# Image block: GELU mixing, strip filtering, window products, batch normalisation

A Trainium2 kernel in raw Bass, and a series of changes to it. Each change is traced through the code, then its result is given.

Each image group stays in the SBUF tensor `X` while five engines work through nine stages per group. The PE writes products and transposes into the eight PSUM banks, ACT applies GELU and copies, the DVE adds results back into `X` and measures moments, and Pool computes coefficients and some elementwise work. Buffers such as `strip`, `patch` and `qb` have a few slots each; a semaphore made by `rsem` starts at its ring size through `start_rings`, so `slot(n)` waits until a slot is free and `after(n)` waits until item n is done. `stage_end` drains each engine and joins all five on `s_stage`. The last part computes batch moments over both groups and writes the normalised, leaky output.

## The inputs

The reference program's inputs, by name, type and shape:

~~~text
x: float32 [8, 128, 128, 32]
L0_conv_w1: float32 [32, 4]
L0_conv_wg: float32 [4, 32, 32]
L0_conv_w2: float32 [32, 4]
L1_conv_kernel: float32 [4, 4]
L2_conv_W_qk: float32 [288, 32]
L2_conv_b_qk: float32 [288]
L2_conv_temperature: float32 [4]
L3_conv_W1: float32 [32, 9]
L3_conv_b1: float32 [9]
L3_conv_gamma: float32 [32]
L3_conv_beta: float32 [32]
~~~

## The kernel

This version passes the check below. Parts that the changes do not touch are left out, as marked.

~~~python
import numpy as np
import concourse.bass as bass
from concourse import mybir
from contextlib import ExitStack
P = 128
B, H, W, C = 8, 128, 128, 32
G = P // C
NS = B // G
PIX = W * H
MULTI = 4
HEADS, WS = 4, 8
CK = C // HEADS
NWIN = W // WS
N = WS * WS
TAPS = 4
PW, PH = 16, 8
OW = PW - TAPS + 1
OH = PH + TAPS - 1
STRIPS = -(-W // OW)
LAST_W = W - OW * (STRIPS - 1)
QUARTERS, QP = 4, 4
QH = QP * PH
COLS = 96
K9 = 9
BANK = 512
CHUNK = 4 * BANK
RING = 2
DEEP = 4
ROWS = 8
GN_EPS, BN_EPS, LEAKY = 1e-5, 1e-3, 0.3
FIELDS = [
# ... lines 32 to 40 left out
NCONST = _n
def build(nc, x, consts, choose, out):
    fp32 = mybir.dt.float32
    ALU = mybir.AluOpType
    ACT = mybir.ActivationFunctionType
    ds = bass.ds
    ctx = ExitStack()
    with ctx:
        def sb(name, cols):
            return ctx.enter_context(nc.sbuf_tensor(name, [P, cols], fp32))
        def sem(name):
            return ctx.enter_context(nc.semaphore(name))
        X = sb("X", NS * PIX)
        cst = sb("cst", NCONST)
        ST = sb("ST", NS * 4 * H)
        MW = NWIN * NWIN * (C + 1)
# ... lines 57 to 65 left out
        ps = ctx.enter_context(nc.psum_tensor("ps", [P, 8, BANK], fp32))
# ... lines 67 to 69 left out
        def c(name, rows=slice(0, P)):
            a, n = AT[name]
            return cst[rows, a:a + n]
# ... lines 73 to 78 left out
        def columns(s, w):
            return X5[:, ds(s * 4, 4), ds(w, 1), :].rearrange("p b o h -> p (b o) h")
        def rows4(v):
            return v.rearrange("p (b h) -> p b h", b=4)
        def part(at, shape):
            n = int(np.prod(shape))
            v = work[:, at:at + n]
            names = "abcdef"[:len(shape)]
            pat = "p (" + " ".join(names) + ") -> p " + " ".join(names)
            return v.rearrange(pat, **{k: s for k, s in zip(names[1:], shape[1:])}), at + n
        LOADS, LW = 4, 8
# ... lines 90 to 111 left out
        ring_sems = {}
        def rsem(name, owner, ring=RING):
            s = sem(name)
            ring_sems.setdefault(owner, []).append((s, ring))
            return s
        def after(n, ring=RING):
            return n + 1 + ring
        def slot(n):
            return n + 1
        s_const = sem("consts_loaded")
# ... lines 122 to 128 left out
        s_inst = sem("bank_measured")
        s_bank = sem("bank_copied")
        s_aggr = sem("moments_ready")
        s_pool = sem("pool_step")
        s_y = sem("y_ready")
        s_zp = sem("z_projected")
        s_zs = rsem("z_ready", "act")
        s_x1 = rsem("z_added", "dve")
        s_strip = sem("strip_ready")
        s_next = rsem("next_strip_ready", "pool")
        s_zero = sem("buffers_zeroed")
        s_zero0 = sem("first_buffer_zeroed")
        s_pt = sem("patches_transposed")
        s_pc = rsem("patches_copied", "act", DEEP)
        s_cv = rsem("pair_filtered", "pe", 2 * DEEP)
        s_x2 = rsem("pair_added", "dve", 2 * RING)
        s_xn = sem("windows_normalised")
        s_wt = sem("windows_projected")
        s_xw = rsem("xw_ready", "act")
        s_kh = rsem("kh_ready", "dve")
        s_m = rsem("m_summed", "pe")
        s_mc = rsem("m_copied", "act")
        s_sp = sem("sums_projected")
        s_qb = sem("query_bias_ready")
        s_xb = rsem("query_bias_added", "dve", 1)
        s_xg = rsem("query_bias_added_second", "pool", 1)
        s_mh = sem("mh_ready")
        s_r = sem("r_summed")
        s_rc = rsem("r_copied", "act")
        s_xt = rsem("r_transposed", "pe")
        s_x3 = rsem("x3_written", "dve")
        s_xc = sem("x3n_ready")
        s_tp = rsem("t_projected", "pe", DEEP)
        s_td = rsem("t_stored", "dve", DEEP)
        s_sm = sem("s_summed")
        s_ss = sem("s_stored")
        s_sel = sem("sel_loaded")
        s_sc = sem("s_spread")
        s_v = rsem("v_ready", "dve", DEEP)
        s_g = sem("bn_step")
        s_fc = sem("out_s_spread")
# ... lines 170 to 176 left out
        STAGES = 9
        UNITS = PIX // CHUNK * MULTI
        ENG = 5
        def alone(eng):
            eng.sem_inc(s_passed, 1)
        def stage_end(eng, s, k):
            eng.drain().then_inc(s_stage, 1)
            eng.wait_ge(s_stage, s * (STAGES * ENG) + (k + 1) * ENG)
            alone(eng)
        def start_rings(eng, owner):
            for s, ring in ring_sems.get(owner, []):
                eng.sem_inc(s, ring)
        def spread_s(s, n, bank):
            return nc.tensor.matmul(ps[:, bank, :], sel[:, n, :], ST[:, ds(s * (4 * H), 4 * H)], start=True, stop=True)
        def norm_strip(eng, done, s, t, u, lo, hi):
            eng.tensor_scalar(strip[:, u, :, lo:hi].rearrange("p h w -> p w h"),
                              X3[:, ds(s * W + t * OW + (lo - 1), hi - lo), :], rstd, nmr,
                              ALU.mult, ALU.add).then_inc(done, 1)
        block = ctx.enter_context(nc.Block())
        @block.sync
        def _(sp):
            def load(s, n, u):
                sp.dma_start(stage[:, u, :, :],
                             x[s * G:s * G + G, :, ds(n * LW, LW), :].rearrange("g h w c -> h g (w c)")
                             ).then_inc(s_load[u], 16)
            sp.dma_start(ident, consts[:, 0:P]).then_inc(s_ident, 16)
            for u in range(LOADS):
                load(0, u, u)
            sp.dma_start(cst[:, P:NCONST], consts[:, P:NCONST]).then_inc(s_const, 16)
            for s in range(NS):
                with sp.Fori(1, W // LW // LOADS) as i:
                    for u in range(LOADS):
                        sp.wait_ge(s_lined, i * 4 + (s * 16 + u - 3))
                        alone(sp)
                        load(s, i * LOADS + u, u)
                for k in range(STAGES):
                    if k == 5:
                        sp.dma_start(sel[:, :, :], choose[:, :, :]).then_inc(s_sel, 16)
                    if k == 7 and s + 1 < NS:
                        for u in range(LOADS):
                            load(s + 1, u, u)
                    sp.drain().then_inc(s_stage, 1)
                    sp.wait_ge(s_stage, s * (STAGES * ENG) + (k + 1) * ENG)
            with sp.Fori(0, NS) as s:
                with sp.Fori(0, 4) as i:
                    for u in range(RING):
                        sp.wait_ge(s_fe, after(s * 32 + i * 8 + (4 * u + 3), DEEP))
                        for g in range(G):
                            o = out.rearrange("i h (b w) c -> h i b (w c)", b=4)
                            o = o[:, ds(s * G + g, 1), :, ds(i * (8 * C) + 4 * C * u, 4 * C)].rearrange("h a b w -> h (a b) w")
                            sp.dma_start(o, ob[:, u, g, :, :, :].rearrange("p b w c -> p b (w c)")).then_inc(s_out[u], 16)
            for u in range(RING):
                sp.wait_ge(s_out[u], NS * 4 * 64 + 64)
        @block.tensor
        def _(pe):
# ... lines 232 to 235 left out
            with pe.Fori(0, NS) as s:
# ... lines 237 to 246 left out
                with pe.Fori(0, PIX // CHUNK) as i:
                    for m in range(MULTI):
                        k = s * UNITS + i * MULTI + m
                        pe.wait_ge(s_y, k + 1)
                        pe.wait_ge(s_zs, slot(k))
                        for b in range(4):
                            last = pe.matmul(ps[:, 4 * (m % 2) + b, :], wg[:, m, :], yb[:, m, b * BANK:(b + 1) * BANK],
                                             start=True, stop=True)
                        last.then_inc(s_zp, 1)
                stage_end(pe, s, 1)
                def to_patches(t, u, q):
                    nn = (s * STRIPS + t) * QUARTERS + q
                    if q == 0:
                        pe.wait_ge(s_next, s * (STRIPS - 2) + t + 1)
                        if u == 1:
                            pe.wait_ge(s_strip, s * 2 + 2)
                    pe.wait_ge(s_pc, slot(nn))
                    for k in range(QP):
                        rows = strip[:, u, q * QH + k * PH:q * QH + (k + 1) * PH, :]
                        last = pe.transpose(ps[:, q, k * P:k * P + P], rows.rearrange("p h w -> p (h w)"), ident)
                    last.then_inc(s_pt, 1)
                def filtered(t, q):
                    nn = (s * STRIPS + t) * QUARTERS + q
                    pe.wait_ge(s_pc, after(nn, DEEP))
                    for par in range(2):
                        pe.wait_ge(s_x2, slot(nn * 2 + par))
                        for k in range(par, QP, 2):
                            last = pe.matmul(ps[:, DEEP + 2 * (q % 2) + par, k // 2 * (OW * OH):(k // 2 + 1) * (OW * OH)],
                                             patch[:, q, k, :], c("fir"), start=True, stop=True)
                        last.then_inc(s_cv, 1)
                def two_strips(t, last=False):
                    for u in range(2):
                        for q in range(QUARTERS):
                            t1, q1 = u + (q + 1) // QUARTERS, (q + 1) % QUARTERS
                            if not (last and t1 == 2):
                                to_patches(t + t1, t1 % 2, q1)
                            filtered(t + u, q)
                pe.wait_ge(s_strip, s * 2 + 1)
                to_patches(0, 0, 0)
                with pe.Fori(0, STRIPS // 2 - 1) as i:
                    two_strips(i * 2)
                two_strips(STRIPS - 2, last=True)
                stage_end(pe, s, 2)
                def project(w1, n, xu, hf):
                    nn = s * 32 + n
                    if hf == 0:
                        pe.wait_ge(s_xn, s * 16 + w1 + 1)
                    pe.wait_ge(s_xw, slot(nn))
                    pe.wait_ge(s_kh, slot(nn))
                    for what, bank in ((ident, 0), (c("wk"), 2)):
                        for pp in range(4):
                            h1 = 2 * (4 * hf + pp)
                            px = xn[:, xu, h1:h1 + 2, :, :].rearrange("p h j i -> p (h j i)")
                            o = ps[:, bank + hf, pp * P:pp * P + P]
# ... lines 301 to 305 left out
                def m_sum(n, u):
                    nn = s * 32 + n
                    pe.wait_ge(s_xw, after(nn))
                    pe.wait_ge(s_kh, after(nn))
                    pe.wait_ge(s_mc, slot(nn))
                    for pp in range(4):
                        for g in range(G):
                            last = pe.matmul(ps[C * g:C * g + C, 4 + u, pp * P:pp * P + P],
                                             xw[:, u, pp, C * g:C * g + C], kh[:, u, pp, g, :],
                                             start=True, stop=True)
                    last.then_inc(s_m, 1)
# ... lines 317 to 330 left out
                m_sum(31, 1)
                pe.wait_ge(s_mc, after(s * 32 + 31))
                pe.matmul(ps[:, 6, 0:NWIN * NWIN], c("wk"), mall[:, :, :, C:C + 1].rearrange("p a b o -> p (a b o)"),
                          start=True, stop=True).then_inc(s_sp, 1)
                stage_end(pe, s, 3)
                def r_sum(w1, n, mu, hf):
                    nn = s * 32 + n
                    if hf == 0:
                        pe.wait_ge(s_mh, s * 16 + w1 + 1)
                    pe.wait_ge(s_rc, slot(nn))
                    for hp in range(2):
                        for hd in range(HEADS):
                            mvg = mh[:, mu, 8 * hf + hp:8 * hf + hp + 7:2, :, hd * CK:hd * CK + CK]
                            o = ps[N * hp:N * hp + N, hf, :].rearrange("p (q g d) -> p q g d", q=4, g=G)
                            last = pe.matmul(o[:, :, :, hd * CK:hd * CK + CK], wq[:, hd, :], mvg,
                                             start=(hd == 0), stop=(hd == HEADS - 1))
                    last.then_inc(s_r, 1)
                def r_back(n, u):
                    nn = s * 32 + n
                    pe.wait_ge(s_rc, after(nn))
                    pe.wait_ge(s_x3, slot(nn))
                    for q in range(4):
                        last = pe.transpose(ps[:, 2 + u, q * P:q * P + P], rs[:, u, q, :], ident)
                    last.then_inc(s_xt, 1)
# ... lines 355 to 370 left out
                with pe.Fori(0, 8) as i:
                    for u in range(DEEP):
                        nn = s * 32 + i * DEEP + u
                        pe.wait_ge(s_xc, nn + 1)
                        pe.wait_ge(s_td, slot(nn))
                        for w in range(4):
                            last = pe.matmul(ps[:, u, w * COLS:w * COLS + COLS], xc[:, u, w * H:w * H + H], c("w9"),
# ... lines 378 to 391 left out
                for n in range(32):
                    pe.wait_ge(s_v, slot(s * 32 + n))
                    spread_s(s, n, n % DEEP).then_inc(s_sc, 1)
                stage_end(pe, s, 7)
                stage_end(pe, s, 8)
            pe.wait_ge(s_g, 2)
            pe.matmul(ps[:, DEEP, 0:NS], c("mean8"), bns[:, 0:2], start=True, stop=True).then_inc(s_g, 1)
            pe.wait_ge(s_g, 7)
            pe.matmul(ps[:, DEEP + 1, 0:NS], c("mean8"), bns[:, 4:6], start=True, stop=True).then_inc(s_g, 1)
            with pe.Fori(0, NS) as s:
                def out_s(n):
                    pe.wait_ge(s_fv, slot(s * 32 + n))
                    spread_s(s, n, n % DEEP).then_inc(s_fc, 1)
                def out_t(n):
                    nn = s * 32 + n
                    pe.wait_ge(s_fo, nn + 1)
                    pe.wait_ge(s_fe, slot(nn))
                    for w in range(4):
                        last = pe.transpose(ps[:, DEEP + n % DEEP, w * P:w * P + P], row[:, n % ROWS, w * H:w * H + H],
                                            ident)
                    last.then_inc(s_ft, 1)
# ... lines 413 to 419 left out
        def _(act):
# ... lines 421 to 425 left out
            with act.Fori(0, NS) as s:
# ... lines 427 to 433 left out
                def gelu_y(i, m):
                    act.activation(yb[:, m, :], X[:, ds(s * PIX + i * CHUNK, CHUNK)], ACT.Gelu,
                                   scale=l0s[:, m:m + 1], bias=l0s[:, MULTI + m:MULTI + m + 1]).then_inc(s_y, 1)
                def gelu_z(i, m):
                    k = s * UNITS + i * MULTI + m
                    act.wait_ge(s_zp, k + 1)
                    act.wait_ge(s_x1, slot(k))
                    act.activation(zb[:, m % 2, :], ps[:, 4 * (m % 2):4 * (m % 2) + 4, :].rearrange("p a b -> p (a b)"),
                                   ACT.Gelu).then_inc(s_zs, 1)
# ... lines 443 to 453 left out
                with act.Fori(0, STRIPS) as t:
                    for q in range(QUARTERS):
                        nn = (s * STRIPS + t) * QUARTERS + q
                        act.wait_ge(s_pt, nn + 1)
                        act.wait_ge(s_cv, slot(nn * 2 + 1))
                        act.activation(patch[:, q, :, :].rearrange("p a b -> p (a b)"), ps[:, q, :], ACT.Copy
                                       ).then_inc(s_pc, 1)
                stage_end(act, s, 2)
                def copy_xw(n, u):
                    nn = s * 32 + n
                    act.wait_ge(s_wt, nn + 1)
                    act.wait_ge(s_m, slot(nn))
                    act.activation(xw[:, u, :, :].rearrange("p a b -> p (a b)"), ps[:, u, :], ACT.Copy
                                   ).then_inc(s_xw, 1)
                def copy_m(n, u):
                    nn = s * 32 + n
                    act.wait_ge(s_m, after(nn))
                    src = ps[:, 4 + u, :].rearrange("p (a b) -> p a b", b=N)[:, :, 0:C + 1]
                    dst = work[:, ds(n * (8 * (C + 1)), 8 * (C + 1))].rearrange("p (a b) -> p a b", b=C + 1)
                    act.activation(dst, src, ACT.Copy).then_inc(s_mc, 1)
# ... lines 474 to 482 left out
                def spread_m(w1, u):
                    act.wait_ge(s_r, s * 32 + w1 * 2 + 2)
                    for g in range(G):
                        src = work[C * g:C * g + C, ds(w1 * (NWIN * (C + 1)), NWIN * (C + 1))
                                   ].rearrange("p (a b) -> p a b", b=C + 1)[:, :, 0:C]
                        last = act.activation(mh[C * g:C * g + C, u, :, g, :], src, ACT.Copy)
                    last.then_inc(s_mh, 1)
                def copy_r(n, u):
                    nn = s * 32 + n
                    act.wait_ge(s_r, after(nn) + RING)
                    act.wait_ge(s_xt, slot(nn))
                    act.activation(rs[:, u, :, :].rearrange("p a b -> p (a b)"), ps[:, u, :], ACT.Copy
                                   ).then_inc(s_rc, 1)
# ... lines 496 to 508 left out
                with act.Fori(0, 8) as i:
                    for u in range(DEEP):
                        nn = s * 32 + i * DEEP + u
                        act.wait_ge(s_tp, slot(nn))
                        act.activation(xc[:, u, :], X[:, ds(s * PIX + i * (DEEP * BANK) + u * BANK, BANK)], ACT.Identity,
                                       scale=rstd, bias=nmr).then_inc(s_xc, 1)
                for k in range(5, STAGES):
                    stage_end(act, s, k)
            for s in range(NS):
                def norm(n, u):
                    act.wait_ge(s_fv, after(s * 32 + n, DEEP))
                    act.activation(row[:, u, :], row[:, u, :], ACT.Identity, scale=bns[:, 12 + s:13 + s],
                                   bias=bns[:, 15:16]).then_inc(s_fy, 1)
                def lay(n, j, k, i):
                    act.wait_ge(s_ft, after(s * 32 + n, ROWS))
                    if j == 0:
                        act.wait_ge(s_out[k], s * 256 + i * 64 + 64)
                    o = ob[:, k, :, :, j, :].rearrange("p g b c -> p b g c")
                    act.activation(o, ps[:, DEEP + j, :].rearrange("p (b g c) -> p b g c", b=4, g=G), ACT.Copy
                                   ).then_inc(s_fe, 1)
                LEAD = 4
# ... lines 530 to 540 left out
        def _(dve):
            start_rings(dve, "dve")
            with dve.Fori(0, NS) as s:
                def measure(i, u):
                    for b in range(2 * u, 2 * u + 2):
                        dve.wait_ge(s_in, after(s * 32 + i * 8 + b) + RING)
                        dve.bn_stats(stats[:, ds(i * 48 + 6 * b, 6)], ps[:, b, :]).then_inc(s_inst, 1)
                def moments(n):
                    dve.drain()
                    dve.bn_aggr(mv[:, :], stats[:, 0:6 * n]).then_inc(s_aggr, 1)
# ... lines 551 to 561 left out
                with dve.Fori(0, PIX // CHUNK) as i:
                    x_in = X[:, ds(s * PIX + i * CHUNK, CHUNK)]
                    for m in range(MULTI):
                        k = s * UNITS + i * MULTI + m
                        dve.wait_ge(s_zs, after(k))
                        dve.wait_ge(s_x1, slot(k) + 1)
                        dve.scalar_tensor_tensor(acc if m < MULTI - 1 else x_in, zb[:, m % 2, :],
                                                 c("w2")[:, m:m + 1], acc if m else x_in, ALU.mult, ALU.add
                                                 ).then_inc(s_x1, 1)
                    dve.wait_ge(s_x1, after(k))
                    alone(dve)
                    for b in range(4):
                        dve.bn_stats(stats[:, ds(i * 24 + 6 * b, 6)], X[:, ds(s * PIX + i * CHUNK + b * BANK, BANK)])
                moments(32)
                stage_end(dve, s, 1)
                def add_quarter(t, q, ow):
                    nn = ((s * STRIPS + t) * QUARTERS + q) * 2
                    for par in range(2):
                        dve.wait_ge(s_cv, after(nn + par, 2 * DEEP))
                        dve.wait_ge(s_x2, after(nn + par - 1, 2 * RING))
                        src = ps[:, DEEP + 2 * (q % 2) + par, 0:2 * OW * OH].rearrange("p (k w h) -> p w k h", k=2, h=OH)
                        top = q * QH + par * PH - 2
                        parts = ((0, 2),)
                        if top < 0 or top + 2 * PH + OH > H:
                            parts = ((0, 1), (1, 2))
                        for a, b in parts:
                            h0 = top + a * 2 * PH
                            if b - a == 2:
                                v = X3[:, ds(s * W + t * OW, ow), h0:h0 + 4 * PH]
                                v = v.rearrange("p w (k h) -> p w k h", k=2)[:, :, :, 0:OH]
                                add = src[:, 0:ow]
                            else:
                                lo, n = max(0, -h0), min(OH, H - h0)
                                v = X3[:, ds(s * W + t * OW, ow), h0 + lo:h0 + n]
                                add = src[:, 0:ow, a, lo:n]
                            last = dve.tensor_tensor(v, v, add, ALU.add)
                        last.then_inc(s_x2, 1)
                def measure_quarter(t, q, ow):
                    nn = ((s * STRIPS + t) * QUARTERS + q) * 2
                    dve.wait_ge(s_x2, after(nn + (2 if q < QUARTERS - 1 else 1), 2 * RING))
                    alone(dve)
                    dve.bn_stats(stats[:, ds(t * (6 * QUARTERS) + 6 * q, 6)],
                                 X3[:, ds(s * W + t * OW, ow), q * QH:(q + 1) * QH])
                def add_strip(t, ow):
                    dve.wait_ge(s_next, s * (STRIPS - 2) + t + (2 if ow == OW else 1))
                    add_quarter(t, 0, ow)
                    for q in range(1, QUARTERS):
                        add_quarter(t, q, ow)
                        measure_quarter(t, q - 1, ow)
                    measure_quarter(t, QUARTERS - 1, ow)
                dve.memset(strip[:, 0, :, 0:1], 0.0)
                norm_strip(dve, s_strip, s, 0, 0, 1, PW)
                norm_strip(dve, s_strip, s, 1, 1, 0, PW)
                dve.wait_ge(s_strip, s * 2 + 2)
                alone(dve)
                with dve.Fori(0, STRIPS - 1) as t:
                    add_strip(t, OW)
                add_strip(STRIPS - 1, LAST_W)
                moments(STRIPS * QUARTERS)
                stage_end(dve, s, 2)
                def norm_windows(w1, u):
                    dve.tensor_scalar(xn[:, u, :, :, :].rearrange("p h j i -> p j i h"),
                                      X4[:, ds(s * 8, 8), ds(w1, 1), :].rearrange("p j a (i h) -> p (j a) i h", i=WS),
                                      rstd, nmr, ALU.mult, ALU.add).then_inc(s_xn, 1)
                def keys(n, u):
                    nn = s * 32 + n
                    dve.wait_ge(s_wt, nn + 1)
                    dve.wait_ge(s_m, slot(nn))
                    for hp in range(2):
                        rows = slice(N * hp, N * hp + N)
                        k_in = ps[rows, 2 + u, :].rearrange("p (a g d) -> p a g d", a=4, g=G)
                        bias = c("bk", rows).rearrange("p (o g d) -> p o g d", o=1, g=G).broadcast_to([N, 4, G, C])
                        o = kh[rows, u, :, :, N * hp:N * hp + C]
                        last = dve.tensor_tensor(o, k_in, bias, ALU.add)
                    last.then_inc(s_kh, 1)
# ... lines 637 to 647 left out
                dve.wait_ge(s_sp, s + 1)
                dve.scalar_tensor_tensor(ksum[:, :], c("bkc").broadcast_to([P, NWIN * NWIN]), float(N),
                                         ps[:, 6, 0:NWIN * NWIN], ALU.mult, ALU.add)
                stage_end(dve, s, 3)
                dve.memset(mh[:, 0, :, :, :], 0.0).then_inc(s_zero0, 1)
                with dve.Fori(0, 16) as i:
                    def half_windows(hf):
                        return X3[:, ds(s * W + i * WS, WS), 64 * hf:64 * hf + 64]
                    def measure_x3(hf):
                        dve.wait_ge(s_x3, after(s * 32 + i * 2 + hf))
                        alone(dve)
                        dve.bn_stats(stats[:, ds(i * 12 + 6 * hf, 6)], half_windows(hf))
                    def windows(hf):
                        return half_windows(hf).rearrange("p j (q i) -> p j q i", i=WS)
                    dve.wait_ge(s_qb, s * 32 + i * 2 + 1)
                    dve.tensor_tensor(windows(0), windows(0), qb[:, 0, :, :, :].rearrange("p q j i -> p j q i"),
                                      ALU.add).then_inc(s_xb, 1)
                    for hf in range(2):
                        nn = s * 32 + i * 2 + hf
                        dve.wait_ge(s_xt, after(nn))
                        dve.wait_ge(s_xg if hf else s_xb, after(s * NWIN + i, 1))
                        src = ps[:, 2 + hf, :].rearrange("p (q j i) -> p j q i", j=WS, i=WS)
                        dve.tensor_tensor(windows(hf), windows(hf), src, ALU.add).then_inc(s_x3, 1)
                    measure_x3(0)
                    measure_x3(1)
                moments(32)
                stage_end(dve, s, 4)
                with dve.Fori(0, 8) as i:
                    for u in range(DEEP):
                        nn = s * 32 + i * DEEP + u
                        dve.wait_ge(s_tp, after(nn, DEEP))
                        o = T[:, ds(i * (4 * DEEP) + 4 * u + 1, 4), :]
                        bias = c("b9").rearrange("p (o n) -> p o n", o=1).broadcast_to([P, 4, G * K9])
                        src = ps[:, u, 0:4 * COLS].rearrange("p (w n) -> p w n", n=COLS)[:, :, 0:G * K9]
                        dve.tensor_tensor(o, src, bias, ALU.add).then_inc(s_td, 1)
                dve.drain()
                dve.memset(T[:, 0:2, :], 0.0)
# ... lines 685 to 691 left out
                with dve.Fori(0, 8) as i:
                    def measure_v(u):
                        dve.wait_ge(s_v, after(s * 32 + i * DEEP + u, DEEP))
                        alone(dve)
                        dve.bn_stats(stats[:, ds(i * (6 * DEEP) + 6 * u, 6)], vb[:, u, :])
                    for u in range(DEEP):
                        dve.wait_ge(s_sc, s * 32 + i * DEEP + (u + 1))
                        dve.scalar_tensor_tensor(rows4(vb[:, u, :]), columns(s, i * DEEP + u), minus_mean,
                                                 rows4(ps[:, u, :]), ALU.add, ALU.mult).then_inc(s_v, 1)
                        if u:
                            measure_v(u - 1)
# ... lines 703 to 712 left out
            def step(ins):
                ins.then_inc(s_g, 1)
                steps[0] += 1
                dve.wait_ge(s_g, steps[0])
            step(dve.tensor_reduce(bns[:, 8:9], ps[:, DEEP, 0:NS], mybir.AxisListType.X, ALU.add))
            step(dve.tensor_scalar(bns[:, 4:6], bns[:, 0:2], bns[:, 8:9], None, ALU.subtract))
            step(dve.tensor_tensor(bns[:, 4:6], bns[:, 4:6], bns[:, 4:6], ALU.mult))
            dve.tensor_tensor(bns[:, 4:6], bns[:, 4:6], bns[:, 2:4], ALU.add).then_inc(s_g, 1)
            dve.wait_ge(s_g, 8)
            steps[0] = 8
# ... lines 723 to 729 left out
            for s in range(NS):
                def scaled(n, u):
                    dve.wait_ge(s_fc, n + (s * 32 + 1))
                    dve.wait_ge(s_ft, slot(n + s * 32))
                    dve.scalar_tensor_tensor(rows4(row[:, u, :]), columns(s, n), vall[:, 4 * s + 3:4 * s + 4],
                                             rows4(ps[:, u % DEEP, :]), ALU.add, ALU.mult).then_inc(s_fv, 1)
                def leaky(n, u):
                    dve.wait_ge(s_fy, n + (s * 32 + 1))
                    dve.scalar_tensor_tensor(row[:, u, :], row[:, u, :], LEAKY, row[:, u, :], ALU.mult, ALU.max
                                             ).then_inc(s_fl, 1)
# ... lines 740 to 742 left out
                    for u in range(ROWS):
                        scaled(i * ROWS + (u + 2), (u + 2) % ROWS)
                        leaky(i * ROWS + u, u)
                for n in range(32 - ROWS, 32):
                    if n + 2 < 32:
                        scaled(n + 2, (n + 2) % ROWS)
                    leaky(n, n % ROWS)
        @block.gpsimd
        def _(pool):
            start_rings(pool, "pool")
            pool.memset(warm[:, :], 0.0).then_inc(s_warm, 1)
            pool.wait_ge(s_const, 16)
            pool.tensor_tensor(c("wk"), c("wk"), c("temp"), ALU.mult)
            pool.tensor_tensor(c("bk"), c("bk"), c("temp"), ALU.mult)
            pool.tensor_tensor(c("bkc"), c("bkc"), c("tempc"), ALU.mult)
            PS = 18
            for s in range(NS):
                cnt = [0]
                def step(ins):
                    cnt[0] += 1
                    ins.then_inc(s_pool, 1)
                    pool.wait_ge(s_pool, s * PS + cnt[0])
                    alone(pool)
                def coefficients(k):
                    pool.wait_ge(s_aggr, s * 5 + k + 1)
                    step(pool.tensor_tensor(ve, mv[:, 1:2], c("gn_eps"), ALU.add))
                    step(pool.tensor_tensor(rstd, ve, c("root"), ALU.pow))
                    step(pool.tensor_tensor(minus_mean, mv[:, 0:1], c("minus"), ALU.mult))
                    step(pool.tensor_tensor(nmr, minus_mean, rstd, ALU.mult))
                coefficients(0)
                step(pool.tensor_tensor(l0s[:, 0:MULTI], c("w1"), rstd.broadcast_to([P, MULTI]), ALU.mult))
                step(pool.tensor_tensor(l0s[:, MULTI:2 * MULTI], c("w1"), nmr.broadcast_to([P, MULTI]), ALU.mult))
                stage_end(pool, s, 0)
                coefficients(1)
                stage_end(pool, s, 1)
                pool.memset(kh[:, :, :, :, :], 0.0)
                pool.drain()
                for hp in range(2):
                    last = pool.memset(kh[N * hp:N * hp + N, :, :, :, N * hp + C:N * hp + C + 1], 1.0)
                last.then_inc(s_zero, 1)
                pool.drain()
                for t in range(2, STRIPS):
                    pool.wait_ge(s_pt, (s * STRIPS + t - 1) * QUARTERS)
                    if t == STRIPS - 1:
                        pool.memset(strip[:, t % 2, :, LAST_W + 1:PW], 0.0)
                    norm_strip(pool, s_next, s, t, t % 2, 0, PW if t < STRIPS - 1 else LAST_W + 1)
                coefficients(2)
                stage_end(pool, s, 2)
                stage_end(pool, s, 3)
                pool.memset(mh[:, 1, :, :, :], 0.0).then_inc(s_zero, 1)
                with pool.Fori(0, NWIN) as w1:
                    half = NWIN // 2
                    for hf in range(2):
                        pool.wait_ge(s_xg if hf else s_xb, slot(s * NWIN + w1))
                        pool.tensor_tensor(
                            qb[:, hf, :, :, :].rearrange("p q j i -> p q (j i)"),
                            c("bq").rearrange("p (o n) -> p o n", o=1).broadcast_to([P, half, N]),
                            ksum[:, ds(w1 * NWIN + hf * half, half)].rearrange("p (q o) -> p q o", o=1
                                                                               ).broadcast_to([P, half, N]),
                            ALU.mult).then_inc(s_qb, 1)
                    pool.wait_ge(s_qb, s * 32 + w1 * 2 + 2)
                    v = X3[:, ds(s * W + w1 * WS, WS), half * WS:2 * half * WS].rearrange("p j (q i) -> p j q i", i=WS)
                    pool.tensor_tensor(v, v, qb[:, 1, :, :, :].rearrange("p q j i -> p j q i"), ALU.add
                                       ).then_inc(s_xg, 1)
                coefficients(3)
                assert cnt[0] == PS
                stage_end(pool, s, 4)
                stage_end(pool, s, 5)
                stage_end(pool, s, 6)
                stage_end(pool, s, 7)
                stage_end(pool, s, 8)
            va = vall[:, :].rearrange("p (s k) -> p k s", k=4)
            pool.tensor_tensor(bns[:, 0:2], va[:, 0, :], va[:, 2, :], ALU.mult).then_inc(s_g, 1)
            pool.tensor_tensor(bns[:, 2:4], va[:, 1, :], va[:, 2, :], ALU.mult)
            pool.drain()
            pool.tensor_tensor(bns[:, 2:4], bns[:, 2:4], va[:, 2, :], ALU.mult).then_inc(s_g, 1)
            pool.wait_ge(s_g, 9)
            pool.tensor_tensor(bns[:, 10:11], bns[:, 9:10], c("bn_eps"), ALU.add).then_inc(s_g, 1)
            pool.wait_ge(s_g, 10)
            pool.tensor_tensor(bns[:, 10:11], bns[:, 10:11], c("root"), ALU.pow).then_inc(s_g, 1)
# ... lines 823 to 829 left out
def constants(w1, wg, w2, fir, W_qk, b_qk, temperature, W9, b9, gamma, beta):
    t = np.zeros((P, NCONST), np.float32)
    def put(name, a):
        at, n = AT[name]
        t[:, at:at + n] = np.asarray(a, np.float32).reshape(P, n)
# ... lines 835 to 839 left out
    put("w2", np.tile(w2, (G, 1)))
# ... lines 841 to 851 left out
    put("temp", np.broadcast_to(np.tile(heads, G), (P, P)))
    put("bk", np.broadcast_to(np.tile(b_qk[N * HEADS:], G), (P, P)))
    put("bkc", np.tile(b_qk[N * HEADS:], G))
    put("tempc", np.tile(heads, G))
# ... lines 856 to 858 left out
    put("bq", np.tile(np.repeat(bq, CK, axis=0), (G, 1)))
# ... lines 860 to 863 left out
    put("b9", np.broadcast_to(np.tile(b9, G), (P, G * K9)))
# ... lines 865 to 869 left out
    put("mean8", np.tile(np.eye(C), (G, G)) / B)
    put("w1", np.tile(w1, (G, 1)))
    put("gamma", np.tile(gamma, G))
    put("beta", np.tile(beta, G))
# ... lines 874 to 876 left out
def kernel(x, L0_conv_w1, L0_conv_wg, L0_conv_w2, L1_conv_kernel, L2_conv_W_qk, L2_conv_b_qk, L2_conv_temperature,
# ... lines 878 to 889 left out
    ins = [nc.dram_tensor(k, a.shape, mybir.dt.float32, kind="ExternalInput").ap() for k, a in arrays.items()]
    out = nc.dram_tensor("out", (B, H, W, C), mybir.dt.float32, kind="ExternalOutput").ap()
# ... lines 892 to 894 left out
~~~

## The check

Each version is built for the chip and then run in the instruction-level simulator with its race detector on. The run must end, and the outputs must be finite and agree with the reference within bounds. A version can fail by a data race (a PSUM bank conflict among them), a semaphore race, a deadlock, NaN or inf, wrong values, a read of memory that it has not written, or a refusal by the build. The simulator fills memory that was never written with NaN and refuses most reads of bytes that still belong to an earlier tile.

## Change 1, to the kernel above

~~~diff
--- before.py
+++ after.py
@@ -150,8 +150,8 @@
         s_mc = rsem("m_copied", "act")
         s_sp = sem("sums_projected")
         s_qb = sem("query_bias_ready")
-        s_xb = rsem("query_bias_added", "dve", 1)
-        s_xg = rsem("query_bias_added_second", "pool", 1)
+        s_xb = sem("query_bias_added")
+        s_xg = sem("query_bias_added_odd")
         s_mh = sem("mh_ready")
         s_r = sem("r_summed")
         s_rc = rsem("r_copied", "act")
@@ -613,7 +613,6 @@
                 norm_strip(dve, s_strip, s, 0, 0, 1, PW)
                 norm_strip(dve, s_strip, s, 1, 1, 0, PW)
                 dve.wait_ge(s_strip, s * 2 + 2)
-                alone(dve)
                 with dve.Fori(0, STRIPS - 1) as t:
                     add_strip(t, OW)
                 add_strip(STRIPS - 1, LAST_W)
@@ -665,7 +664,7 @@
                     for hf in range(2):
                         nn = s * 32 + i * 2 + hf
                         dve.wait_ge(s_xt, after(nn))
-                        dve.wait_ge(s_xg if hf else s_xb, after(s * NWIN + i, 1))
+                        dve.wait_ge(s_xg if hf else s_xb, s * NWIN + i + 1)
                         src = ps[:, 2 + hf, :].rearrange("p (q j i) -> p j q i", j=WS, i=WS)
                         dve.tensor_tensor(windows(hf), windows(hf), src, ALU.add).then_inc(s_x3, 1)
                     measure_x3(0)
@@ -756,7 +755,7 @@
             pool.tensor_tensor(c("bk"), c("bk"), c("temp"), ALU.mult)
             pool.tensor_tensor(c("bkc"), c("bkc"), c("tempc"), ALU.mult)
             PS = 18
-            for s in range(NS):
+            with pool.Fori(0, NS) as s:
                 cnt = [0]
                 def step(ins):
                     cnt[0] += 1
@@ -781,11 +780,18 @@
                     last = pool.memset(kh[N * hp:N * hp + N, :, :, :, N * hp + C:N * hp + C + 1], 1.0)
                 last.then_inc(s_zero, 1)
                 pool.drain()
-                for t in range(2, STRIPS):
+                def next_strip(t, u, hi):
                     pool.wait_ge(s_pt, (s * STRIPS + t - 1) * QUARTERS)
-                    if t == STRIPS - 1:
-                        pool.memset(strip[:, t % 2, :, LAST_W + 1:PW], 0.0)
-                    norm_strip(pool, s_next, s, t, t % 2, 0, PW if t < STRIPS - 1 else LAST_W + 1)
+                    alone(pool)
+                    norm_strip(pool, s_next, s, t, u, 0, hi)
+                with pool.Fori(1, STRIPS // 2 - 1) as i:
+                    for u in range(2):
+                        next_strip(i * 2 + u, u, PW)
+                next_strip(STRIPS - 2, 0, PW)
+                pool.wait_ge(s_pt, (s * STRIPS + STRIPS - 2) * QUARTERS)
+                alone(pool)
+                pool.memset(strip[:, 1, :, LAST_W + 1:PW], 0.0)
+                norm_strip(pool, s_next, s, STRIPS - 1, 1, 0, LAST_W + 1)
                 coefficients(2)
                 stage_end(pool, s, 2)
                 stage_end(pool, s, 3)
@@ -793,7 +799,8 @@
                 with pool.Fori(0, NWIN) as w1:
                     half = NWIN // 2
                     for hf in range(2):
-                        pool.wait_ge(s_xg if hf else s_xb, slot(s * NWIN + w1))
+                        if hf == 0:
+                            pool.wait_ge(s_xb, s * NWIN + w1)
                         pool.tensor_tensor(
                             qb[:, hf, :, :, :].rearrange("p q j i -> p q (j i)"),
                             c("bq").rearrange("p (o n) -> p o n", o=1).broadcast_to([P, half, N]),
~~~

The change makes s_xb and s_xg plain semaphores, renumbers their waits, drops the Pool engine's wait on s_xg and an alone(dve), and rolls Pool loops into Fori. Two things are to be checked: whether qb[:, 1] is rewritten only after the Pool add that reads it, and whether each DVE wait on s_xb or s_xg passes only after the matching bias add.

Each trip of Pool's loop over `w1` writes qb[:, 0], then qb[:, 1], and ends with the add to X3 that reads qb[:, 1] and increments s_xg. The next trip writes qb[:, 1] again. For s = 0 and w1 = 1 the only wait between them is `pool.wait_ge(s_xb, s * NWIN + w1)`, which asks for 1. The DVE's first add in window 0 supplies that, and it depends on the first product through s_qb, never on Pool's add. The earlier wait on s_qb counts the two products of window 0. So no semaphore wait orders Pool's read of qb[:, 1] before the overwrite.

The Trainium skill, "GPSIMD Engine Reference", has each core finish its share before the next instruction, and both instructions cover the same partitions. By that account this pair would do no harm on a chip; the race detector still asks for a wait.

Both semaphores now start at 0. The adds of window i bring each to s * 16 + i + 1, exactly what the DVE waits for, so those waits hold. The unordered write to `qb` remains as a data race.

Verdict: it fails with a data race.

Result: the version failed with a data race.

~~~text
RaceCondition: Single-core race (core 0)
WRITE(work) without proper synchronization with prior op READ(work) which is Pool instruction #42, but this WRITE is only synchronized with Pool instructions through #41.
Prior Instruction I-4463 :  PL TensorTensor out=[dt.float32@X_set:R[Pool_tmp_4474][[32768, 128], [128, 8], [1, 64]]] in=[dt.float32@X_set:R[Pool_tmp_4474][[32768, 128], [128, 8], [1, 64]], dt.float32@work_set+14080:[[15616, 128], [8, 8], [64, 8], [1, 8]]] op=AluOpType.add  update:S[query_bias_added_odd]++1
Current Instruction I-4447 :  PL TensorTensor out=[dt.float32@work_set+14080:[[15616, 128], [1, 512]]] in=[dt.float32@cst_set+1427:[[2147, 128], [0, 8], [1, 64]], dt.float32@ksum_set:R[Pool_tmp_4452][[256, 128], [1, 8], [0, 64]]] op=AluOpType.mult  update:S[query_bias_ready]++1
~~~

## Change 2, to the kernel above

~~~diff
--- before.py
+++ after.py
@@ -613,7 +613,6 @@
                 norm_strip(dve, s_strip, s, 0, 0, 1, PW)
                 norm_strip(dve, s_strip, s, 1, 1, 0, PW)
                 dve.wait_ge(s_strip, s * 2 + 2)
-                alone(dve)
                 with dve.Fori(0, STRIPS - 1) as t:
                     add_strip(t, OW)
                 add_strip(STRIPS - 1, LAST_W)
@@ -665,7 +664,7 @@
                     for hf in range(2):
                         nn = s * 32 + i * 2 + hf
                         dve.wait_ge(s_xt, after(nn))
-                        dve.wait_ge(s_xg if hf else s_xb, after(s * NWIN + i, 1))
+                        dve.wait_ge(s_xg if hf else s_xb, s * NWIN + i + 1)
                         src = ps[:, 2 + hf, :].rearrange("p (q j i) -> p j q i", j=WS, i=WS)
                         dve.tensor_tensor(windows(hf), windows(hf), src, ALU.add).then_inc(s_x3, 1)
                     measure_x3(0)
@@ -756,7 +755,7 @@
             pool.tensor_tensor(c("bk"), c("bk"), c("temp"), ALU.mult)
             pool.tensor_tensor(c("bkc"), c("bkc"), c("tempc"), ALU.mult)
             PS = 18
-            for s in range(NS):
+            with pool.Fori(0, NS) as s:
                 cnt = [0]
                 def step(ins):
                     cnt[0] += 1
@@ -781,11 +780,18 @@
                     last = pool.memset(kh[N * hp:N * hp + N, :, :, :, N * hp + C:N * hp + C + 1], 1.0)
                 last.then_inc(s_zero, 1)
                 pool.drain()
-                for t in range(2, STRIPS):
+                def next_strip(t, u, hi):
                     pool.wait_ge(s_pt, (s * STRIPS + t - 1) * QUARTERS)
-                    if t == STRIPS - 1:
-                        pool.memset(strip[:, t % 2, :, LAST_W + 1:PW], 0.0)
-                    norm_strip(pool, s_next, s, t, t % 2, 0, PW if t < STRIPS - 1 else LAST_W + 1)
+                    alone(pool)
+                    norm_strip(pool, s_next, s, t, u, 0, hi)
+                with pool.Fori(1, STRIPS // 2 - 1) as i:
+                    for u in range(2):
+                        next_strip(i * 2 + u, u, PW)
+                next_strip(STRIPS - 2, 0, PW)
+                pool.wait_ge(s_pt, (s * STRIPS + STRIPS - 2) * QUARTERS)
+                alone(pool)
+                pool.memset(strip[:, 1, :, LAST_W + 1:PW], 0.0)
+                norm_strip(pool, s_next, s, STRIPS - 1, 1, 0, LAST_W + 1)
                 coefficients(2)
                 stage_end(pool, s, 2)
                 stage_end(pool, s, 3)
~~~

The change renumbers the DVE's wait on s_xg and s_xb before the second window add, drops an alone(dve), and rolls the Pool engine's image and strip loops into Fori. Two things are to be checked: whether next_strip writes a half of strip only after its earlier transposes finish, and whether the s_xg wait holds the DVE until Pool's add to that X3 half has finished.

STRIPS is 10 and QUARTERS is 4, and `to_patches` increments s_pt once per quarter. `next_strip` waits for (s * 10 + t - 1) * 4, which counts every quarter through strip t - 2, the previous tenant of half t % 2. The loop covers strips 2 to 7, the tail covers 8 and 9, and the memset for strip 9 stands behind the same count. This place holds.

s_xg is still registered with ring 1, so it starts at 1 and Pool's add for window i brings it to s * 16 + i + 2. The changed wait asks for s * 16 + i + 1, one add too few. s_xt counts PE transposes of `rs`, which do not depend on that add. The DVE is not held.

The same line serves hf = 0 earlier in the DVE's queue. s_xb also starts at 1, so in the first window the wait for 1 passes before the DVE's own bias add has finished. The next add reads those X3 bytes. By the Trainium skill, "VectorE: DVE Perf Modes", the drain between Vector instructions does not make such a read safe. This is the first race met, on `X`.

Verdict: it fails with a data race.

Result: the version failed with a data race.

~~~text
RaceCondition: Single-core race (core 0)
READ(X) without proper synchronization with prior op WRITE(X) which is DVE instruction #341, but this READ is only synchronized with DVE instructions through #340.
Prior Instruction I-3557 : DVE TensorTensor out=[dt.float32@X_set:R[DVE_tmp_3566][[32768, 128], [128, 8], [1, 64]]] in=[dt.float32@X_set:R[DVE_tmp_3566][[32768, 128], [128, 8], [1, 64]], dt.float32@work_set+13568:[[15616, 128], [8, 8], [64, 8], [1, 8]]] op=AluOpType.add  update:S[query_bias_added]++1
Current Instruction I-3578 : DVE TensorTensor wait:S[query_bias_added]>=R[DVE_tmp_3575] out=[dt.float32@X_set:R[DVE_tmp_3566][[32768, 128], [128, 8], [1, 64]]] in=[dt.float32@X_set:R[DVE_tmp_3566][[32768, 128], [128, 8], [1, 64]], dt.float32@ps_set+1024:[[4096, 128], [8, 8], [64, 8], [1, 8]]] op=AluOpType.add  update:S[x3_written]++1
~~~

## Change 3, to the kernel above

~~~diff
--- before.py
+++ after.py
@@ -150,8 +150,7 @@
         s_mc = rsem("m_copied", "act")
         s_sp = sem("sums_projected")
         s_qb = sem("query_bias_ready")
-        s_xb = rsem("query_bias_added", "dve", 1)
-        s_xg = rsem("query_bias_added_second", "pool", 1)
+        s_xb = rsem("query_bias_added", "dve")
         s_mh = sem("mh_ready")
         s_r = sem("r_summed")
         s_rc = rsem("r_copied", "act")
@@ -258,8 +257,6 @@
                     nn = (s * STRIPS + t) * QUARTERS + q
                     if q == 0:
                         pe.wait_ge(s_next, s * (STRIPS - 2) + t + 1)
-                        if u == 1:
-                            pe.wait_ge(s_strip, s * 2 + 2)
                     pe.wait_ge(s_pc, slot(nn))
                     for k in range(QP):
                         rows = strip[:, u, q * QH + k * PH:q * QH + (k + 1) * PH, :]
@@ -281,7 +278,7 @@
                             if not (last and t1 == 2):
                                 to_patches(t + t1, t1 % 2, q1)
                             filtered(t + u, q)
-                pe.wait_ge(s_strip, s * 2 + 1)
+                pe.wait_ge(s_strip, s * 2 + 2)
                 to_patches(0, 0, 0)
                 with pe.Fori(0, STRIPS // 2 - 1) as i:
                     two_strips(i * 2)
@@ -613,7 +610,6 @@
                 norm_strip(dve, s_strip, s, 0, 0, 1, PW)
                 norm_strip(dve, s_strip, s, 1, 1, 0, PW)
                 dve.wait_ge(s_strip, s * 2 + 2)
-                alone(dve)
                 with dve.Fori(0, STRIPS - 1) as t:
                     add_strip(t, OW)
                 add_strip(STRIPS - 1, LAST_W)
@@ -659,13 +655,14 @@
                         dve.bn_stats(stats[:, ds(i * 12 + 6 * hf, 6)], half_windows(hf))
                     def windows(hf):
                         return half_windows(hf).rearrange("p j (q i) -> p j q i", i=WS)
-                    dve.wait_ge(s_qb, s * 32 + i * 2 + 1)
-                    dve.tensor_tensor(windows(0), windows(0), qb[:, 0, :, :, :].rearrange("p q j i -> p j q i"),
-                                      ALU.add).then_inc(s_xb, 1)
+                    for hf in range(2):
+                        dve.wait_ge(s_qb, s * 32 + i * 2 + (hf + 1))
+                        dve.tensor_tensor(windows(hf), windows(hf), qb[:, hf, :, :, :].rearrange("p q j i -> p j q i"),
+                                          ALU.add).then_inc(s_xb, 1)
                     for hf in range(2):
                         nn = s * 32 + i * 2 + hf
                         dve.wait_ge(s_xt, after(nn))
-                        dve.wait_ge(s_xg if hf else s_xb, after(s * NWIN + i, 1))
+                        dve.wait_ge(s_xb, after(nn))
                         src = ps[:, 2 + hf, :].rearrange("p (q j i) -> p j q i", j=WS, i=WS)
                         dve.tensor_tensor(windows(hf), windows(hf), src, ALU.add).then_inc(s_x3, 1)
                     measure_x3(0)
@@ -756,7 +753,7 @@
             pool.tensor_tensor(c("bk"), c("bk"), c("temp"), ALU.mult)
             pool.tensor_tensor(c("bkc"), c("bkc"), c("tempc"), ALU.mult)
             PS = 18
-            for s in range(NS):
+            with pool.Fori(0, NS) as s:
                 cnt = [0]
                 def step(ins):
                     cnt[0] += 1
@@ -781,29 +778,32 @@
                     last = pool.memset(kh[N * hp:N * hp + N, :, :, :, N * hp + C:N * hp + C + 1], 1.0)
                 last.then_inc(s_zero, 1)
                 pool.drain()
-                for t in range(2, STRIPS):
+                def next_strip(t, u, hi):
                     pool.wait_ge(s_pt, (s * STRIPS + t - 1) * QUARTERS)
-                    if t == STRIPS - 1:
-                        pool.memset(strip[:, t % 2, :, LAST_W + 1:PW], 0.0)
-                    norm_strip(pool, s_next, s, t, t % 2, 0, PW if t < STRIPS - 1 else LAST_W + 1)
+                    alone(pool)
+                    norm_strip(pool, s_next, s, t, u, 0, hi)
+                with pool.Fori(1, STRIPS // 2 - 1) as i:
+                    for u in range(2):
+                        next_strip(i * 2 + u, u, PW)
+                next_strip(STRIPS - 2, 0, PW)
+                pool.wait_ge(s_pt, (s * STRIPS + STRIPS - 2) * QUARTERS)
+                alone(pool)
+                pool.memset(strip[:, 1, :, LAST_W + 1:PW], 0.0)
+                norm_strip(pool, s_next, s, STRIPS - 1, 1, 0, LAST_W + 1)
                 coefficients(2)
                 stage_end(pool, s, 2)
                 stage_end(pool, s, 3)
                 pool.memset(mh[:, 1, :, :, :], 0.0).then_inc(s_zero, 1)
                 with pool.Fori(0, NWIN) as w1:
-                    half = NWIN // 2
                     for hf in range(2):
-                        pool.wait_ge(s_xg if hf else s_xb, slot(s * NWIN + w1))
+                        half = NWIN // 2
+                        pool.wait_ge(s_xb, slot(s * 32 + w1 * 2 + hf))
                         pool.tensor_tensor(
                             qb[:, hf, :, :, :].rearrange("p q j i -> p q (j i)"),
                             c("bq").rearrange("p (o n) -> p o n", o=1).broadcast_to([P, half, N]),
                             ksum[:, ds(w1 * NWIN + hf * half, half)].rearrange("p (q o) -> p q o", o=1
                                                                                ).broadcast_to([P, half, N]),
                             ALU.mult).then_inc(s_qb, 1)
-                    pool.wait_ge(s_qb, s * 32 + w1 * 2 + 2)
-                    v = X3[:, ds(s * W + w1 * WS, WS), half * WS:2 * half * WS].rearrange("p j (q i) -> p j q i", i=WS)
-                    pool.tensor_tensor(v, v, qb[:, 1, :, :, :].rearrange("p q j i -> p j q i"), ALU.add
-                                       ).then_inc(s_xg, 1)
                 coefficients(3)
                 assert cnt[0] == PS
                 stage_end(pool, s, 4)
~~~

The change moves the second query-bias add from Pool to the DVE under one two-slot s_xb, waits for both first strips at once on the PE, and rolls Pool loops into Fori. Two things are to be checked: whether Pool's wait on s_xb protects each half of qb until the DVE has read it, and whether the s_next and s_strip waits cover every strip that to_patches reads.

s_xb now has ring 2 and starts at 2 through `start_rings(dve, "dve")`; each of the DVE's two bias adds per window increments it. For n = s * 32 + w1 * 2 + hf, Pool waits for slot(n) = n + 1, which needs n - 1 finished adds, numbered 0 to n - 2. Add n - 2 is the one that read the same half of `qb` one window before. In the other direction the DVE waits for s_qb to reach n + 1, which is product n. Its second add waits for after(nn) = nn + 3, the start of 2 plus adds 0 to nn. Each half is protected both ways.

The DVE increments s_strip twice per image group, and the PE now waits for s * 2 + 2 before its first `to_patches`, so strips 0 and 1 are both complete. s_next starts at 2 and gains 8 per image group: strips 2 to 7 from three trips of two, then 8 and 9. For t of 0 or 1 the wait s * 8 + t + 1 is already met; for t from 2 it needs t - 1 increments in this group, which is strips 2 to t. Every strip read is covered.

Verdict: it passes the check.

Result: the version passed the check.

## Change 4, on top of change 3

~~~diff
--- before.py
+++ after.py
@@ -187,10 +187,6 @@
                 eng.sem_inc(s, ring)
         def spread_s(s, n, bank):
             return nc.tensor.matmul(ps[:, bank, :], sel[:, n, :], ST[:, ds(s * (4 * H), 4 * H)], start=True, stop=True)
-        def norm_strip(eng, done, s, t, u, lo, hi):
-            eng.tensor_scalar(strip[:, u, :, lo:hi].rearrange("p h w -> p w h"),
-                              X3[:, ds(s * W + t * OW + (lo - 1), hi - lo), :], rstd, nmr,
-                              ALU.mult, ALU.add).then_inc(done, 1)
         block = ctx.enter_context(nc.Block())
         @block.sync
         def _(sp):
@@ -256,7 +252,7 @@
                 def to_patches(t, u, q):
                     nn = (s * STRIPS + t) * QUARTERS + q
                     if q == 0:
-                        pe.wait_ge(s_next, s * (STRIPS - 2) + t + 1)
+                        pe.wait_ge(s_strip, s * STRIPS + t + 1)
                     pe.wait_ge(s_pc, slot(nn))
                     for k in range(QP):
                         rows = strip[:, u, q * QH + k * PH:q * QH + (k + 1) * PH, :]
@@ -278,7 +274,6 @@
                             if not (last and t1 == 2):
                                 to_patches(t + t1, t1 % 2, q1)
                             filtered(t + u, q)
-                pe.wait_ge(s_strip, s * 2 + 2)
                 to_patches(0, 0, 0)
                 with pe.Fori(0, STRIPS // 2 - 1) as i:
                     two_strips(i * 2)
@@ -571,6 +566,10 @@
                         dve.bn_stats(stats[:, ds(i * 24 + 6 * b, 6)], X[:, ds(s * PIX + i * CHUNK + b * BANK, BANK)])
                 moments(32)
                 stage_end(dve, s, 1)
+                def norm_strip(t, u, lo, hi):
+                    dve.tensor_scalar(strip[:, u, :, lo:hi].rearrange("p h w -> p w h"),
+                                      X3[:, ds(s * W + t * OW + (lo - 1), hi - lo), :], rstd, nmr,
+                                      ALU.mult, ALU.add).then_inc(s_strip, 1)
                 def add_quarter(t, q, ow):
                     nn = ((s * STRIPS + t) * QUARTERS + q) * 2
                     for par in range(2):
@@ -599,19 +598,26 @@
                     alone(dve)
                     dve.bn_stats(stats[:, ds(t * (6 * QUARTERS) + 6 * q, 6)],
                                  X3[:, ds(s * W + t * OW, ow), q * QH:(q + 1) * QH])
-                def add_strip(t, ow):
-                    dve.wait_ge(s_next, s * (STRIPS - 2) + t + (2 if ow == OW else 1))
+                def add_strip(t, ow, nxt=None):
+                    dve.wait_ge(s_strip, s * STRIPS + t + (2 if ow == OW else 1))
                     add_quarter(t, 0, ow)
                     for q in range(1, QUARTERS):
                         add_quarter(t, q, ow)
                         measure_quarter(t, q - 1, ow)
+                    if nxt:
+                        if nxt[3] < PW:
+                            dve.memset(strip[:, 1, :, nxt[3]:PW], 0.0)
+                        norm_strip(*nxt)
                     measure_quarter(t, QUARTERS - 1, ow)
                 dve.memset(strip[:, 0, :, 0:1], 0.0)
-                norm_strip(dve, s_strip, s, 0, 0, 1, PW)
-                norm_strip(dve, s_strip, s, 1, 1, 0, PW)
-                dve.wait_ge(s_strip, s * 2 + 2)
-                with dve.Fori(0, STRIPS - 1) as t:
-                    add_strip(t, OW)
+                norm_strip(0, 0, 1, PW)
+                norm_strip(1, 1, 0, PW)
+                with dve.Fori(0, STRIPS // 2 - 2) as i:
+                    for u in range(2):
+                        add_strip(i * 2 + u, OW, (i * 2 + (u + 2), u, 0, PW))
+                add_strip(STRIPS - 4, OW, (STRIPS - 2, 0, 0, PW))
+                add_strip(STRIPS - 3, OW, (STRIPS - 1, 1, 0, LAST_W + 1))
+                add_strip(STRIPS - 2, OW)
                 add_strip(STRIPS - 1, LAST_W)
                 moments(STRIPS * QUARTERS)
                 stage_end(dve, s, 2)
@@ -746,7 +752,6 @@
                     leaky(n, n % ROWS)
         @block.gpsimd
         def _(pool):
-            start_rings(pool, "pool")
             pool.memset(warm[:, :], 0.0).then_inc(s_warm, 1)
             pool.wait_ge(s_const, 16)
             pool.tensor_tensor(c("wk"), c("wk"), c("temp"), ALU.mult)
@@ -778,18 +783,6 @@
                     last = pool.memset(kh[N * hp:N * hp + N, :, :, :, N * hp + C:N * hp + C + 1], 1.0)
                 last.then_inc(s_zero, 1)
                 pool.drain()
-                def next_strip(t, u, hi):
-                    pool.wait_ge(s_pt, (s * STRIPS + t - 1) * QUARTERS)
-                    alone(pool)
-                    norm_strip(pool, s_next, s, t, u, 0, hi)
-                with pool.Fori(1, STRIPS // 2 - 1) as i:
-                    for u in range(2):
-                        next_strip(i * 2 + u, u, PW)
-                next_strip(STRIPS - 2, 0, PW)
-                pool.wait_ge(s_pt, (s * STRIPS + STRIPS - 2) * QUARTERS)
-                alone(pool)
-                pool.memset(strip[:, 1, :, LAST_W + 1:PW], 0.0)
-                norm_strip(pool, s_next, s, STRIPS - 1, 1, 0, LAST_W + 1)
                 coefficients(2)
                 stage_end(pool, s, 2)
                 stage_end(pool, s, 3)
~~~

The change moves the remaining strip normalisation from Pool to the DVE inside add_strip, counts all strips on s_strip, and drops Pool's start_rings call. Two things are to be checked: whether norm_strip overwrites a half of strip only after the PE has transposed its old contents, and whether every semaphore still waited on gets the starting count that its waits assume.

`add_strip(t, ...)` calls `norm_strip(*nxt)` for strip t + 2, into half t % 2, after `add_quarter(t, 3, ow)`. That quarter waits on s_cv for both pairs of quarter 3. The PE's `filtered` increments s_cv after waiting on s_pc, and ACT increments s_pc after waiting on s_pt. By the Trainium skill, "TensorE: Matmul & The Clock Gate", matmuls finish in program order, so all four quarters of strip t have left that half. The memset for strip 9 stands at the same point in `add_strip` for strip 7.

The source is safe too: strip t + 2 reads the last column of strip t + 1, and `add_strip` for t + 1 first waits for s_strip to reach s * 10 + t + 3, which includes that read.

s_strip starts at 0 and gets ten increments per image group: two direct, six in three trips, two in the tail. The PE's wait s * 10 + t + 1 therefore means strips 0 to t. s_next stays registered to "pool" but no printed wait uses it, so its missing start count holds nothing up. s_xb belongs to "dve" and is still started. The PE asks for strip t + 1 before `filtered(t, 3)`, and that strip needs nothing later from the PE than `filtered(t - 1, 3)`, earlier in its queue, so no circle forms.

Verdict: it passes the check.

Result: the version passed the check.

## Change 5, to the kernel above

~~~diff
--- before.py
+++ after.py
@@ -613,7 +613,6 @@
                 norm_strip(dve, s_strip, s, 0, 0, 1, PW)
                 norm_strip(dve, s_strip, s, 1, 1, 0, PW)
                 dve.wait_ge(s_strip, s * 2 + 2)
-                alone(dve)
                 with dve.Fori(0, STRIPS - 1) as t:
                     add_strip(t, OW)
                 add_strip(STRIPS - 1, LAST_W)
@@ -665,7 +664,7 @@
                     for hf in range(2):
                         nn = s * 32 + i * 2 + hf
                         dve.wait_ge(s_xt, after(nn))
-                        dve.wait_ge(s_xg if hf else s_xb, after(s * NWIN + i, 1))
+                        dve.wait_ge(s_xg if hf else s_xb, s * NWIN + i + 1)
                         src = ps[:, 2 + hf, :].rearrange("p (q j i) -> p j q i", j=WS, i=WS)
                         dve.tensor_tensor(windows(hf), windows(hf), src, ALU.add).then_inc(s_x3, 1)
                     measure_x3(0)
@@ -756,7 +755,7 @@
             pool.tensor_tensor(c("bk"), c("bk"), c("temp"), ALU.mult)
             pool.tensor_tensor(c("bkc"), c("bkc"), c("tempc"), ALU.mult)
             PS = 18
-            for s in range(NS):
+            with pool.Fori(0, NS) as s:
                 cnt = [0]
                 def step(ins):
                     cnt[0] += 1
@@ -781,11 +780,18 @@
                     last = pool.memset(kh[N * hp:N * hp + N, :, :, :, N * hp + C:N * hp + C + 1], 1.0)
                 last.then_inc(s_zero, 1)
                 pool.drain()
-                for t in range(2, STRIPS):
+                def next_strip(t, u, hi):
                     pool.wait_ge(s_pt, (s * STRIPS + t - 1) * QUARTERS)
-                    if t == STRIPS - 1:
-                        pool.memset(strip[:, t % 2, :, LAST_W + 1:PW], 0.0)
-                    norm_strip(pool, s_next, s, t, t % 2, 0, PW if t < STRIPS - 1 else LAST_W + 1)
+                    alone(pool)
+                    norm_strip(pool, s_next, s, t, u, 0, hi)
+                with pool.Fori(1, STRIPS // 2 - 1) as i:
+                    for u in range(2):
+                        next_strip(i * 2 + u, u, PW)
+                next_strip(STRIPS - 2, 0, PW)
+                pool.wait_ge(s_pt, (s * STRIPS + STRIPS - 2) * QUARTERS)
+                alone(pool)
+                pool.memset(strip[:, 1, :, LAST_W + 1:PW], 0.0)
+                norm_strip(pool, s_next, s, STRIPS - 1, 1, 0, LAST_W + 1)
                 coefficients(2)
                 stage_end(pool, s, 2)
                 stage_end(pool, s, 3)
@@ -793,7 +799,8 @@
                 with pool.Fori(0, NWIN) as w1:
                     half = NWIN // 2
                     for hf in range(2):
-                        pool.wait_ge(s_xg if hf else s_xb, slot(s * NWIN + w1))
+                        if hf == 0:
+                            pool.wait_ge(s_xb, s * NWIN + w1)
                         pool.tensor_tensor(
                             qb[:, hf, :, :, :].rearrange("p q j i -> p q (j i)"),
                             c("bq").rearrange("p (o n) -> p o n", o=1).broadcast_to([P, half, N]),
~~~

The change renumbers the DVE's waits on s_xb and s_xg, keeps one renumbered s_xb wait on Pool in place of two slot waits, drops an alone(dve), and rolls Pool loops into Fori. Two things are to be checked: whether Pool rewrites qb[:, 0] only after the DVE has read it, and whether the DVE touches windows(1) only after Pool's bias add there has finished.

s_xb keeps ring 1, so `start_rings` sets it to 1 before any add. The DVE's bias add for window i reads qb[:, 0] and brings it to s * 16 + i + 2. Pool now waits for s * 16 + w1, which with that start counts adds only through window w1 - 2. At s = 0 and w1 = 1 the wait for 1 passes on the start alone, and Pool writes qb[:, 0] with nothing ordering it after the DVE's read in window 0. For w1 = 2 the DVE can still stand at s_xt in window 0, with window 1's bias unread.

s_xg also starts at 1, and the DVE's wait of s * 16 + i + 1 for windows(1) counts Pool's adds only through window i - 1. That is a second fault. The s_xb wait for windows(0) is short in the same way, and the rewrite of qb[:, 1] has no wait on s_xg.

The qb[:, 0] fault comes first: up to it Pool needs no other engine's progress within this loop, while the DVE's second adds wait behind s_xt for ACT copies and PE transposes. Pool's hf = 0 product also precedes hf = 1. The result is a race on `qb`.

Verdict: it fails with a data race.

Result: the version failed with a data race.

~~~text
RaceCondition: Single-core race (core 0)
WRITE(work) without proper synchronization with prior op READ(work) which is DVE instruction #341, but this WRITE is only synchronized with DVE instructions through #339.
Prior Instruction I-3557 : DVE TensorTensor out=[dt.float32@X_set:R[DVE_tmp_3566][[32768, 128], [128, 8], [1, 64]]] in=[dt.float32@X_set:R[DVE_tmp_3566][[32768, 128], [128, 8], [1, 64]], dt.float32@work_set+13568:[[15616, 128], [8, 8], [64, 8], [1, 8]]] op=AluOpType.add  update:S[query_bias_added]++1
Current Instruction I-4442 :  PL TensorTensor out=[dt.float32@work_set+13568:[[15616, 128], [1, 512]]] in=[dt.float32@cst_set+1427:[[2147, 128], [0, 8], [1, 64]], dt.float32@ksum_set:R[Pool_tmp_4447][[256, 128], [1, 8], [0, 64]]] op=AluOpType.mult  update:S[query_bias_ready]++1
~~~
